# A change to a kernel

A Trainium2 kernel in raw Bass. Each change is traced through the code before it is run; then its result is given, and at the end why.

## The inputs

From the reference program:

~~~python
kernel_name = 'mk_sandwich_d2_jaxref_r8_e1aa6a'
~~~

The reference program's inputs, by name, type and shape:

~~~text
L0_attn_x: float32 [2, 1024, 512]
L0_attn_w_q: float32 [512, 512]
L0_attn_w_k: float32 [512, 512]
L0_attn_w_v: float32 [512, 512]
L0_attn_w_o: float32 [512, 512]
L0_ffn_gate_w: int32 [1376, 512]
L0_ffn_gate_s: float32 [1376, 1]
L0_ffn_up_w: int32 [1376, 512]
L0_ffn_up_s: float32 [1376, 1]
L0_ffn_down_w: int32 [512, 1376]
L0_ffn_down_s: float32 [512, 1]
L1_attn_Wqkv: float32 [512, 544]
L1_attn_Wo: float32 [512, 512]
L1_ffn_W: float32 [512, 512]
L1_ffn_b: float32 [512]
L1_ffn_A: float32 [8, 512, 16]
L1_ffn_B: float32 [8, 16, 512]
L1_ffn_p_scores: float32 [8]
~~~

## The kernel

This version passes the check below. Parts that the changes do not touch are left out, as marked.

~~~python
import itertools
from contextlib import ExitStack
import numpy as np
import concourse.bass as bass
from concourse import mybir
F32 = mybir.dt.float32
F32R = mybir.dt.float32r
BF16 = mybir.dt.bfloat16
I32 = mybir.dt.int32
ALU = mybir.AluOpType
ACT = mybir.ActivationFunctionType
AX = mybir.AxisListType
P = 128
BATCH, SEQ, D = 2, 1024, 512
TOK = BATCH * SEQ
NT = TOK // P
DC = D // P
BLK = 512
NB = TOK // BLK
TB = BLK // P
HEADS, HD = 32, 16
GH = 4
NG = HEADS // GH
ITS = BATCH * NG
HALF = 512
KT = SEQ // P
QT = HALF // P
SCALE = HD ** -0.5
FF = 1376
FT = -(-FF // P)
FLAST = FF - (FT - 1) * P
LN_EPS = 1e-5
ER = 128
# ... lines 34 to 41 left out
GS = GH // SIDES
# ... lines 43 to 55 left out
    if causal:
        out = [out.pop(-1 if n % 2 else 0) for n in range(len(out))]
    return out
def split_product(pe, out, left, right, start, stop):
    pe.matmul(out, left[0], right[0], start=start, stop=False)
# ... lines 61 to 74 stand in the diff
        self.stats = sb(f"stats{tag}", [P, TB, 6], F32)
        self.mv = sb(f"mv{tag}", [P, TB, 2], F32)
        self.rstd = sb(f"rstd{tag}", [P, TB], F32)
        self.tp = ps(f"tp{tag}", [P, 2, DC, P], F32)
        self.loaded = sems("x_loaded")
        self.summed, self.meaned, self.padded, self.rooted, self.inverted, self.normed = (
            sems(n) for n in ("ln_stats", "ln_mean", "ln_var_eps", "ln_root", "ln_rstd", "ln_out"))
        self.turned, self.high_out, self.ready = sems("xn_turned"), sems("xhT_ready"), sems("xT_ready")
    def arrived(self, nb):
        return self.loaded, 16 * (nb + 1)
    def parts(self, nb, c, cols=slice(0, BLK)):
        b = nb % self.buffers
        return self.high[:, b, c, cols], self.low[:, b, c, cols]
def load_block(sp, n, x, nb, free=None):
    if nb:
        sp.wait_ge(n.loaded, 16 * nb)
    if free:
        sp.wait_ge(*free)
    sp.dma_start(n.block(nb), x[BLK * nb:BLK * (nb + 1), :].rearrange("(t p) d -> p t d", p=P)
                 ).then_inc(n.loaded, 16)
def norm_stats(dve, n, nb):
    dve.wait_ge(*n.arrived(nb))
    for i in range(TB):
        dve.bn_stats(n.stats[:, i, :], n.block(nb)[:, i, :]).then_inc(n.summed, 1)
    dve.wait_ge(n.summed, TB * (nb + 1))
    for i in range(TB):
        dve.bn_aggr(n.mv[:, i, :], n.stats[:, i, :]).then_inc(n.meaned, 1)
    dve.wait_ge(n.meaned, TB * (nb + 1))
    dve.tensor_scalar(n.mv[:, :, 1], n.mv[:, :, 1], LN_EPS, None, ALU.add).then_inc(n.padded, 1)
def norm_apply(dve, n, nb):
    dve.wait_ge(n.rooted, nb + 1)
    dve.reciprocal(n.rstd[:, :], n.rstd[:, :]).then_inc(n.inverted, 1)
    dve.wait_ge(n.inverted, nb + 1)
    if nb:
        dve.wait_ge(n.turned, TB * nb)
    for i in range(TB):
        dve.tensor_scalar(n.xn[:, i, :], n.block(nb)[:, i, :], n.mv[:, i, 0:1], n.rstd[:, i:i + 1],
                          ALU.subtract, ALU.mult).then_inc(n.normed, 1)
def norm_vector(dve, n, nb):
    norm_stats(dve, n, nb)
    norm_apply(dve, n, nb)
# ... lines 116 to 142 stand in the diff
        self.raw, self.high, self.low, self.order = {}, {}, {}, list(aps)
        self.aps = aps
        self.chunks = {k: ap.shape[0] // P for k, ap in aps.items()}
        self.loaded = {k: sems(f"{k}_loaded") for k in aps}
        self.high_out, self.ready = sems("weights_high"), sems("weights_ready")
        for k, ap in aps.items():
            shape = [P, ap.shape[0] // P, ap.shape[1]]
            self.raw[k] = (raws or sb)(f"{k}_raw{tag}", shape, F32)
            self.high[k], self.low[k] = (sb(f"{k}_{x}{tag}", shape, F32R) for x in ("high", "low"))
    def load(self, sp):
        for k, ap in self.aps.items():
            sp.dma_start(self.raw[k][:, :, :], ap.rearrange("(c p) e -> p c e", p=P)).then_inc(self.loaded[k], 16)
# ... lines 155 to 159 left out
    def split_high(self, act, keys):
        for k in keys:
            act.wait_ge(self.loaded[k], 16)
            for c in range(self.chunks[k]):
                act.activation(self.high[k][:, c, :], self.raw[k][:, c, :], ACT.Copy).then_inc(self.high_out, 1)
    def split_low(self, dve, keys):
        for k in keys:
            for c in range(self.chunks[k]):
                dve.wait_ge(self.high_out, self.count(k) - self.chunks[k] + c + 1)
                dve.tensor_tensor(self.low[k][:, c, :], self.raw[k][:, c, :], self.high[k][:, c, :].bitcast(F32),
                                  ALU.subtract).then_inc(self.ready, 1)
    def split_piece(self, pool, i):
        k = self.order[0]
        pool.wait_ge(self.loaded[k], 16 * (i + 1))
        pool.tensor_copy(self.high[k][:, i, :], self.raw[k][:, i, :]).then_inc(self.high_out, 1)
        pool.wait_ge(self.high_out, i + 1)
        pool.tensor_tensor(self.low[k][:, i, :], self.raw[k][:, i, :], self.high[k][:, i, :].bitcast(F32),
                           ALU.subtract).then_inc(self.ready, 1)
# ... lines 178 to 184 left out
def store_block(sp, r, n, out, nb):
    sp.wait_ge(r.added, TB * (nb + 1))
    if nb:
        sp.wait_ge(r.stored, 16 * nb)
    sp.dma_start(out[BLK * nb:BLK * (nb + 1), :].rearrange("(t p) d -> p t d", p=P), n.block(nb)
                 ).then_inc(r.stored, 16)
def store_last(sp, r, n, out):
    nb = NB - 1
    sp.wait_ge(r.stored, 16 * nb)
    for i in range(TB):
        sp.wait_ge(r.added, TB * nb + i + 1)
        sp.dma_start(out[BLK * nb + P * i:BLK * nb + P * (i + 1), :], n.block(nb)[:, i, :]).then_inc(r.stored, 16)
    sp.wait_ge(r.stored, 16 * (nb + TB))
class BlockResidual:
    def __init__(self, sb, sems, tag, buffers=1):
        self.y = sb(f"y{tag}", [P, buffers, TB, D], F32)
        self.stats = sb(f"ystats{tag}", [P, TB, 6], F32)
        self.mv = sb(f"ymv{tag}", [P, TB, 2], F32)
        self.rstd = sb(f"yrstd{tag}", [P, TB], F32)
        self.buffers = buffers
        self.summed, self.meaned, self.padded, self.rooted, self.inverted, self.normed, self.added = (
            sems(n) for n in ("y_stats", "y_mean", "y_var_eps", "y_root", "y_rstd", "y_normed", "x_added"))
        self.stored = sems("x_stored")
# ... lines 208 to 221 left out
def block_residual_apply(dve, r, nb):
# ... lines 223 to 225 left out
    for i in range(TB):
        dve.tensor_scalar(r.tile(nb, i), r.tile(nb, i), r.mv[:, i, 0:1], r.rstd[:, i:i + 1],
                          ALU.subtract, ALU.mult).then_inc(r.normed, 1)
def block_residual_add(pool, r, n, nb):
    pool.wait_ge(*n.arrived(nb))
    for i in range(TB):
        pool.wait_ge(r.normed, TB * nb + i + 1)
        x = n.block(nb)[:, i, :]
# ... lines 234 to 247 stand in the diff
        self.vrows = slice(first_v[2], P)
        self.vwide = first_v[3] if self.turned_v else D
        self.vout = late(f"vout{tag}", [P, TB, self.vwide // 2 if self.turned_v else D], F32)
        self.vt = late(f"vt{tag}", [P, BLK], F32) if self.turned_v else None
        self.w = Weights(weights, sems, tag, w_aps, raws)
        self.made, self.vt_out = sems("product_made"), sems("v_rows_ready")
        self.hi_out, self.low_out, self.v_out = sems("part0_ready"), sems("parts_ready"), sems("v_ready")
        self.stored = [sems(f"stored{i}") for i in range(3)]
    def stores(self, u, nb):
        return self.stored[u % 3], 16 * (nb * (self.n_out // 3) + u // 3 + 1)
    def stored_block(self, engine, nb):
# ... lines 259 to 264 stand in the diff
            return self.low_out, nb * self.ns + self.splits.index(u) + 1
        return self.v_out, nb * self.nv + self.vs.index(u) + 1
    def bank_free(self, u, nb):
        ring = 6 if nb < NB - 1 else self.LAST
        if u >= ring:
            return self.taken(u - ring, nb)
        return self.taken(self.n_out + u - ring, nb - 1) if nb else None
    def others_left(self, pe):
        pe.wait_ge(self.n.ready, TB * NB)
# ... lines 274 to 278 left out
    def store(self, sp, nb, u):
        o = self.outputs[u]
        sp.wait_ge(*self.taken(u, nb))
        if u in self.splits:
            s = self.splits.index(u)
            src = self.parts[o[3]:o[3] + o[4], s, :, :].bitcast(F32)
        else:
            s = self.vs.index(u)
            src = self.vout[:, :, :] if o[4] else self.vout[:, s, :].rearrange("p (g c) -> p g c", g=NG)
        if nb or u >= 3:
            sp.wait_ge(*(self.stores(u - 3, nb) if u >= 3 else self.stores(self.n_out + u - 3, nb - 1)))
        sp.dma_start(o[-1](nb, s), src).then_inc(self.stored[u % 3], 16)
    def copy(self, act, nb, u):
        o, bank = self.outputs[u], self.banks[:, self.bank(u, nb), :]
        act.wait_ge(self.made, nb * self.n_out + u + 1)
        if nb:
            act.wait_ge(*self.stores(u, nb - 1))
        if self.turned_v and u == 0:
            if nb:
                act.wait_ge(self.made, nb * self.n_out)
            act.activation(self.vt[self.vrows, :], bank[self.vrows, :], ACT.Copy).then_inc(self.vt_out, 1)
        if u in self.splits:
            rows = slice(o[3], o[3] + o[4])
            act.activation(self.parts[rows, self.splits.index(u), 0, :], bank[rows, :], ACT.Copy,
                           scale=o[5]).then_inc(self.hi_out, 1)
        elif o[4]:
            act.activation(self.vout[:, :, :], bank[:, 0:TB * self.vwide].rearrange(
                "p (t c) -> p t c", t=TB)[:, :, self.vwide // 2:], ACT.Copy).then_inc(self.v_out, 1)
        else:
            act.activation(self.vout[:, self.vs.index(u), :], bank[:, :], ACT.Copy).then_inc(self.v_out, 1)
    def low(self, dve, nb, s):
        u = self.splits[s]
        o = self.outputs[u]
        rows = slice(o[3], o[3] + o[4])
        dve.wait_ge(self.hi_out, nb * self.ns + s + 1)
        dve.scalar_tensor_tensor(out=self.parts[rows, s, 1, :], in0=self.banks[rows, self.bank(u, nb), :], scalar=o[5],
                                 in1=self.parts[rows, s, 0, :].bitcast(F32), op0=ALU.mult, op1=ALU.subtract
                                 ).then_inc(self.low_out, 1)
    def piece(self, pe, nb, u, c):
        o, bank, n, w = self.outputs[u], self.banks[:, self.bank(u, nb), :], self.n, self.w
        if c == 0:
            if nb == 0:
                pe.wait_ge(w.ready, w.count(o[1]))
# ... lines 322 to 328 left out
        if o[4] and u in self.vs:
            ins = pe.transpose(bank[:, c * self.vwide:(c + 1) * self.vwide], self.vt[self.vrows, c * P:(c + 1) * P],
                               self.ident[self.vrows, self.vrows])
        elif u in self.splits:
            ins = split_product(pe, bank, w.parts(o[1], c, slice(o[2], o[2] + P)), n.parts(nb, c), c == 0, c == DC - 1)
        else:
            t = self.vs.index(u)
            ins = split_product(pe, bank, n.parts(nb, c, slice(t * P, (t + 1) * P)),
                                w.parts(o[1], c, slice(o[2], o[2] + o[3])), c == 0, c == DC - 1)
        if c == DC - 1:
            ins.then_inc(self.made, 1)
# ... lines 340 to 352 stand in the diff
            for u in range(self.n_out):
# ... lines 354 to 393 stand in the diff
    top = MAIN + bias_rows
    rows = top + SHIFT
    kh = 1 if causal else GS
    vh = 1 if causal else GH
    ring, n_st = 3, 3
    qst = fixed_sb(f"q_stack{tag}", [P, 3, 2, GS, HALF], F32R)
# ... lines 400 to 425 left out
    TURNS = 2 * ITS
    UNITS = GH * QT
# ... lines 428 to 437 left out
        before = []
# ... lines 439 to 442 left out
    before, units_at = plan_units()
    slot_of, slot_before = [], []
    holder, at = {}, 0
    for n, (t, qt, h) in enumerate(units):
        wide = 2 if key_width(t % 2, qt) > HALF else 1
        at += at % wide
        banks = [(at + j) % 4 for j in range(wide)]
# ... lines 450 to 456 left out
    def step_order(i):
        _, _, _, first, diagonal = steps[i]
# ... lines 459 to 482 left out
    def heads_of(i):
        last = ("mask", 1) if steps[i][4] else ("key",)
# ... lines 485 to 492 left out
    tiles_at, last = quiet + 1, TURNS - 1
# ... lines 494 to 498 left out
    def plan_ahead():
        order, given = [], 0
# ... lines 501 to 519 left out
    def place(t):
        it, half = divmod(t, 2)
        at = slice(SIDE * (it % 2), SIDE * (it % 2) + SIDE)
        cols = slice(SEQ * (it // NG) + HALF * half, SEQ * (it // NG) + HALF * half + HALF)
# ... lines 524 to 526 left out
    with nc.Block() as block:
# ... lines 528 to 538 left out
        def _(sp):
# ... lines 540 to 556 left out
            def fetch(t):
                at, _, _, slot = place(t)
# ... lines 559 to 575 left out
            def spread_inverse(t):
                at, _, _, slot = place(t)
# ... lines 578 to 646 left out
        def _(pool):
# ... lines 648 to 657 left out
            def divide(t):
                _, chunk, cols, slot = place(t)
# ... lines 660 to 716 left out
        def _(act):
            def take_max(t):
# ... lines 719 to 722 left out
                turned = st_ps[0:UNITS, n % n_st, 0:P]
                act.activation(mparts[:, 0, :], turned, ACT.Copy, scale=-1.0).then_inc(m_high, 1)
                act.activation(mrow[:, :], turned, ACT.Copy, scale=-1.0).then_inc(st_used, 1)
            def exps(i):
                first = steps[i][3]
                order = heads_of(i)
# ... lines 729 to 765 left out
        def _(dve):
# ... lines 767 to 833 left out
        def _(pe):
            def row_scores(n, part):
# ... lines 836 to 843 left out
                ins = pe.matmul(s_ps[:, slot_of[n] + part, 0:b - a], qst[at, it % 3, half, h % GS, qt * P:(qt + 1) * P],
# ... lines 845 to 847 left out
            def key_scores(i, h):
# ... lines 849 to 853 left out
                ins = pe.matmul(st_ps[:, n % n_st, first:HALF], kst[at, it % 3, h % kh, kt * P:(kt + 1) * P],
# ... lines 855 to 857 left out
            def mask_keys(i, h, a):
# ... lines 859 to 861 left out
                ins = pe.matmul(st_ps[:, n % n_st, first:first + wide], halves[at, a, :], masks[at, a, 0:wide],
# ... lines 863 to 872 left out
            def values(i, a, b):
                it, half, kt, first, _ = steps[i]
# ... lines 875 to 881 left out
                for h in range(GH):
                    ins = pe.matmul(o_ps[32 * h:32 * h + 32, a:b], vone[:, it % 2, kt, h % vh, :],
# ... lines 884 to 886 left out
            def value_parts(i):
                it, half, kt, first, _ = steps[i]
# ... lines 889 to 909 left out
            for i, (it, half, kt, *_) in enumerate(steps):
# ... lines 911 to 916 left out
                order = step_order(i)
# ... lines 918 to 949 left out
class Output:
    SLOTS = NT // 2
    def __init__(self, sb, load_sb, rest_sb, sems, tag, x, wo_ap, power, first):
        self.x, self.power, self.first = x, power, first
        self.on = sb(f"on{tag}", [P, DC, TOK], F32)
        self.w = Weights(load_sb, sems, tag, {"wo": wo_ap})
        self.xt = load_sb(f"xt{tag}", [P, self.SLOTS, D], F32)
        self.xu = rest_sb(f"xu{tag}", [P, self.SLOTS, D], F32)
        self.onh = sb(f"onhT{tag}", [P, 3, DC, P], F32R)
        self.onl = sb(f"onlT{tag}", [P, 3, DC, P], F32R)
        self.stats = sb(f"ystats{tag}", [P, 4, 6], F32)
        self.mv = sb(f"ymv{tag}", [P, 4, 2], F32)
        self.rstd = sb(f"yrstd{tag}", [P, 4], F32)
        self.shift = sb(f"yshift{tag}", [P, 4], F32)
        self.yn = sb(f"yn{tag}", [P, 2, D], F32)
        self.x_first, self.x_loaded, self.x_last, self.high_out, self.ready, self.made = (sems(n) for n in (
            "x_first_loaded", "x_loaded", "x_last_loaded", "ohT_ready", "oT_ready", "y_made"))
        self.summed, self.meaned, self.padded, self.rooted, self.shifted, self.normed, self.added = (sems(n) for n in (
            "y_stats", "y_mean", "y_var_eps", "y_rstd", "y_shift", "y_normed", "x_added"))
# ... lines 969 to 977 left out
    def load(self, engine, t):
        if t:
            engine.wait_ge(*self.x_in(t - 1))
        engine.dma_start(self.tile(t), self.x[P * t:P * (t + 1), :]).then_inc(self.x_first, 16)
    def load_rest(self, engine):
        for nb, landed in ((NB // 2, self.x_loaded), (NB // 2 + 1, self.x_last)):
            engine.dma_start(self.block(nb), self.x[BLK * nb:BLK * (nb + 1), :].rearrange("(t p) d -> p t d", p=P)
                             ).then_inc(landed, 16)
    def tile_piece(self, pe, t, c, y_ps):
# ... lines 987 to 992 left out
        ins = split_product(pe, y_ps[:, t % 4, :], (self.onh[:, t % 3, c, :], self.onl[:, t % 3, c, :]),
                            self.w.parts("wo", c, slice(0, D)), c == 0, c == DC - 1)
        if c == DC - 1:
            ins.then_inc(self.made, 1)
# ... lines 997 to 1003 left out
    def tile_low(self, dve, t):
# ... lines 1005 to 1007 left out
        dve.tensor_tensor(self.onl[:, t % 3, :, :], self.on[:, :, t * P:(t + 1) * P],
                          self.onh[:, t % 3, :, :].bitcast(F32), ALU.subtract).then_inc(self.ready, 1)
    def tile_stats(self, dve, t, y_ps):
# ... lines 1011 to 1013 left out
        if t >= 4:
            dve.wait_ge(self.normed, t - 3)
# ... lines 1016 to 1018 left out
    def tile_norm(self, dve, t, y_ps):
# ... lines 1020 to 1022 left out
        dve.tensor_scalar(self.yn[:, t % 2, :], y_ps[:, t % 4, :], self.mv[:, t % 4, 0:1],
                          self.rstd[:, t % 4:t % 4 + 1], ALU.subtract, ALU.mult).then_inc(self.normed, 1)
# ... lines 1025 to 1028 left out
    def tile_scale(self, act, t, y_ps):
        act.wait_ge(self.shifted, t - self.first + 1)
        act.wait_ge(self.added, t - 1)
        act.activation(self.yn[:, t % 2, :], y_ps[:, t % 4, :], ACT.Identity, bias=self.shift[:, t % 4:t % 4 + 1],
                       scale=self.rstd[:, t % 4:t % 4 + 1]).then_inc(self.normed, 1)
    def tile_root(self, pool, t):
        pool.wait_ge(self.padded, t + 1)
        if t >= 4:
            pool.wait_ge(self.normed, t - 3)
        pool.tensor_tensor(self.rstd[:, t % 4:t % 4 + 1], self.mv[:, t % 4, 1:2], self.power[:, 0:1], ALU.pow
                           ).then_inc(self.rooted, 1)
    def tile_add(self, pool, t):
        pool.wait_ge(self.normed, t + 1)
# ... lines 1042 to 1044 left out
class Follower:
# ... lines 1046 to 1065 left out
    def norm_tiles(self, act, tiles, out):
        n = self.n
        act.wait_ge(n.inverted, 1)
        for i in tiles:
            act.activation(n.xn[:, i, :], out.tile(i), ACT.Identity, bias=self.shift[:, i:i + 1],
                           scale=n.rstd[:, i:i + 1]).then_inc(n.normed, 1)
# ... lines 1072 to 1086 left out
    def scalar_tile(self, act, t, out):
        if t in (6, 7):
            self.norm_tiles(act, range(2 * t - 12, 2 * t - 10), out)
        if t in (8, 10):
            norm_high(act, self.n, 0, range(t - 8, t - 6))
        if t in self.weights_at:
            self.weights_high(act, self.weights_at.index(t))
    def tensor_tile(self, pe, t):
        if t in (7, 9):
            norm_turn(pe, self.n, self.ident, 0, range(t - 7, t - 5))
# ... lines 1097 to 1104 stand in the diff
        self.n.arrived = lambda nb: (out.added, TB * (nb + 1)) if nb < 2 else (self.n.loaded, 16 * (nb - 1))
        self.shift = slack_sb(f"shift{tag}", [P, TB], F32)
        self.r = BlockResidual(fixed_sb, sems, tag)
        self.y_ps, self.g_ps, self.u_ps = banks[:, 0:TB, :], banks[:, 6, :], banks[:, 7, :]
        self.frows = [P] * (FT - 1) + [FLAST]
        self.scales = []
        for name, shape, ap in (("sg", [P, FT], gate_s), ("su", [P, FT], up_s), ("ds", [P, D], down_s)):
# ... lines 1112 to 1119 left out
        for sb, j0, j1, cols in ((fixed_sb, 0, 2, P), (weights_sb, 2, 8, P), (late_sb, 8, 10, P), (late_sb, 10, 11, FLAST)):
            t = sb(f"wgu{j0}{tag}", [P, j1 - j0, 2, 2, DC, cols], F32R)
            self.gate_up.update({j: (t, j - j0) for j in range(j0, j1)})
        for sb, j0, j1 in ((fixed_sb, 0, 1), (turn_sb, 1, 7), (rest_sb, 7, 11)):
# ... lines 1124 to 1126 left out
        self.kept = sems("x_kept")
        (self.g_made, self.u_made, self.silu_out, self.h_out, self.hh_out, self.hl_out, self.y_made, self.y_scaled,
         self.tile_made) = (sems(k) for k in ("gate", "up", "silu_ready", "h_ready", "h_high", "h_low", "y_made",
                                              "y_scaled", "y_tile_made"))
        self.landed = [sems(f"w_landed{i}") for i in range(4)]
        self.pieces, self.piece_of = [], {}
        def gate_up_piece(j0, j1):
            cols = slice(j0 * P, min(j1 * P, FF))
# ... lines 1135 to 1150 left out
            down_piece(j - 1, j + 1)
        gate_up_piece(10, FT)
        down_piece(9, 10)
        down_piece(10, FT)
        self.ahead = ((0, 1), (2, 3), (4,))
# ... lines 1156 to 1161 stand in the diff
        slot = i % 4
        room = self.land[0:rows, slot, :] if slot < 2 else self.r.y[0:rows, 0, 2 * slot - 4:2 * slot - 2, :].rearrange(
            "p a c -> p (a c)").bitcast(I32)
        return room[:, 0:middle * cols].rearrange("p (m c) -> p m c", m=middle)
    def landed_piece(self, i):
# ... lines 1167 to 1172 left out
    def high(self, act, which):
# ... lines 1174 to 1176 left out
    def low(self, dve, which):
        for i in which:
            dve.wait_ge(self.w_high, i + 1)
            dve.tensor_tensor(self.pieces[i][3], self.landed_piece(i), self.pieces[i][2].bitcast(F32),
                              ALU.subtract).then_inc(self.w_low, 1)
# ... lines 1182 to 1190 left out
    def keep(self, pool, nb, out):
        pool.wait_ge(out.added, TB * (nb + 1))
        if nb > 2:
            pool.wait_ge(self.kept, 16 * (nb - 2))
        pool.dma_start(self.x[BLK * nb:BLK * (nb + 1), :].rearrange("(t p) d -> p t d", p=P), out.block(nb)
                       ).then_inc(self.kept, 16)
# ... lines 1197 to 1203 left out
    def sync(self, sp, out):
# ... lines 1205 to 1207 left out
        for nb in range(NB - 1):
            store_block(sp, r, n, self.x_out, nb)
            if nb + 2 < NB:
                sp.wait_ge(self.kept, 16 * (nb + 1))
                if nb:
                    sp.wait_ge(n.loaded, 16 * nb)
# ... lines 1214 to 1220 stand in the diff
            block_residual_add(pool, self.r, self.n, nb)
    def scalar(self, act, out):
        n, r = self.n, self.r
        act.wait_ge(self.s_loaded, 16 * 3)
        for nb in range(NB):
            for j, k in enumerate(self.frows):
                c = nb * FT + j
                act.wait_ge(self.g_made, c + 1)
                if c:
                    act.wait_ge(self.h_out, c)
                act.activation(self.silu[0:k, :], self.g_ps[0:k, :], ACT.Silu, scale=self.sg[0:k, j:j + 1]
                               ).then_inc(self.silu_out, 1)
                act.wait_ge(self.h_out, c + 1)
                if c >= 2:
# ... lines 1235 to 1237 left out
                    else:
                        act.wait_ge(self.y_made, (FT - 1) * old_nb + old_j + 1)
                act.activation(self.hh[0:k, c % 2, :], self.h[0:k, :], ACT.Copy).then_inc(self.hh_out, 1)
                if nb == 0 and j == 0:
                    act.wait_ge(out.made, NT)
                    act.wait_ge(out.added, NT)
                if nb == 0 and j == 5:
                    act.wait_ge(self.kept, 16 * 2)
                if nb == 0:
# ... lines 1247 to 1257 stand in the diff
        for nb in range(NB):
            for j, k in enumerate(self.frows):
                c = nb * FT + j
                dve.wait_ge(self.u_made, c + 1)
                dve.wait_ge(self.silu_out, c + 1)
                if c:
                    dve.wait_ge(self.hl_out, c)
                dve.scalar_tensor_tensor(out=self.h[0:k, :], in0=self.u_ps[0:k, :], scalar=self.su[0:k, j:j + 1],
                                         in1=self.silu[0:k, :], op0=ALU.mult, op1=ALU.mult).then_inc(self.h_out, 1)
                dve.wait_ge(self.hh_out, c + 1)
                dve.tensor_tensor(self.hl[0:k, c % 2, :], self.h[0:k, :], self.hh[0:k, c % 2, :].bitcast(F32),
                                  ALU.subtract).then_inc(self.hl_out, 1)
                if nb == 0:
                    self.low(dve, self.during.get(j, ()))
                if nb and j == 1:
# ... lines 1273 to 1284 stand in the diff
                dve.wait_ge(self.tile_made, TB * nb + i + 1)
                dve.tensor_tensor(r.tile(nb, i), self.y_ps[:, i, :], self.ds[:, :], ALU.mult).then_inc(self.y_scaled, 1)
# ... lines 1287 to 1292 stand in the diff
            k, c = self.frows[j], nb * FT + j
            t, a = self.down[j]
            if nb == 0:
                pe.wait_ge(self.w_low, self.piece_of["d", j])
            pe.wait_ge(self.hl_out, c + 1)
            if nb and j == 0:
                pe.wait_ge(self.y_scaled, TB * nb)
            if nb == 0 and j == 0:
                pe.wait_ge(out.normed, NT)
            for i in range(TB):
                cols = slice(i * P, (i + 1) * P)
                ins = split_product(pe, self.y_ps[:, i, :], (self.hh[0:k, c % 2, cols], self.hl[0:k, c % 2, cols]),
                                    (t[0:k, a, 0, :], t[0:k, a, 1, :]), j == 0, j == FT - 1)
                if j == FT - 1:
                    ins.then_inc(self.tile_made, 1)
            if j < FT - 1:
                ins.then_inc(self.y_made, 1)
        for nb in range(NB):
            pe.wait_ge(n.ready, TB * (nb + 1))
            for j, k in enumerate(self.frows):
                c = nb * FT + j
                t, a = self.gate_up[j]
                for g, bank, old, made in ((0, self.g_ps, self.silu_out, self.g_made), (1, self.u_ps, self.h_out, self.u_made)):
                    if c:
                        pe.wait_ge(old, c)
                    if nb == 0:
                        pe.wait_ge(self.w_low, self.piece_of["gu", j])
                    for d in range(DC):
# ... lines 1321 to 1333 stand in the diff
                 ident, w_ap, b_ap, a_ap, bm_ap, p_ap):
        self.x_out, self.ident = x_out, ident
        tp = banks[:, 4:6, :].rearrange("p b (c q) -> p b c q", c=DC)
        self.n = Norm(fixed_sb, lambda *_: tp, sems, tag, x=out.block, small_sb=slack_sb)
# ... lines 1338 to 1345 left out
        self.r = BlockResidual(late_sb, sems, tag, buffers=2)
# ... lines 1347 to 1354 left out
        (self.c_loaded, self.u_made, self.u_scaled, self.uh_out, self.u_out, self.z_made, self.m_made, self.z_out,
         self.m_out) = (sems(k) for k in ("bias_loaded", "u_made", "u_scaled", "uh_ready", "uT_ready", "z_made", "m_made",
# ... lines 1357 to 1367 left out
    def sync_first(self, sp, out):
        sp.wait_ge(out.w.ready, out.w.total)
# ... lines 1370 to 1372 left out
        for nb in range(NB - 1):
# ... lines 1374 to 1376 left out
        for nb in range(NB):
            block_residual_add(pool, self.r, self.n, nb)
    def scalar(self, act, out):
# ... lines 1380 to 1382 left out
        for nb in range(NB):
            act.wait_ge(self.u_made, nb + 1)
# ... lines 1385 to 1439 left out
        for nb in range(NB):
# ... lines 1441 to 1466 left out
    def tensor(self, pe, out):
        n, w = self.n, self.w
        for nb in range(NB):
            pe.wait_ge(n.ready, TB * (nb + 1))
            if nb:
                pe.wait_ge(self.u_scaled, nb)
            else:
                pe.wait_ge(w.ready, w.count("a"))
            for c in range(DC):
                ins = split_product(pe, self.u_ps[:, :], w.parts("a", c, slice(0, ER)), n.parts(nb, c),
                                    c == 0, c == DC - 1)
            ins.then_inc(self.u_made, 1)
            if nb == 0:
                pe.wait_ge(w.ready, w.count("bm"))
                pe.wait_ge(out.normed, NT)
            for i in range(TB):
                t = TB * nb + i
                cols = slice(i * P, (i + 1) * P)
                if t >= 2:
                    pe.wait_ge(self.z_out, t - 1)
                for c in range(DC):
                    ins = split_product(pe, self.z_ps[:, t % 2, :], n.parts(nb, c, cols),
                                        w.parts("w", c, slice(0, D)), c == 0, c == DC - 1)
                ins.then_inc(self.z_made, 1)
# ... lines 1491 to 1493 left out
                split_product(pe, self.m_ps[:, t % 2, :], (self.uh[:, nb % 2, cols], self.ul[:, nb % 2, cols]),
                              w.parts("bm", 0, slice(0, D)), True, True).then_inc(self.m_made, 1)
                if i in (1, 2) and nb < NB - 1:
                    norm_turn(pe, n, self.ident, nb + 1, range(2 * i - 2, 2 * i))
def build(nc, x, w_q, w_k, w_v, w_o, gate_w, gate_s, up_w, up_s, down_w, down_s, wqkv, wo1, w1, b1, a1, bm1,
          p1, ident_in, ramp_in, halves_in, masks_in, power_in, fixed_k, bias_q_in, out):
    with ExitStack() as whole:
        xs = [x] + [nc.dram_tensor(f"x{k}", (TOK, D), F32, kind="Internal").ap() for k in range(1, 3)] + [out]
        ident = whole.enter_context(nc.sbuf_tensor("ident", [P, P], F32))
        halves = whole.enter_context(nc.sbuf_tensor("halves", [P, 2, P], BF16))
        masks = whole.enter_context(nc.sbuf_tensor("masks", [P, 2, P], BF16))
        power = whole.enter_context(nc.sbuf_tensor("power", [P, TB], F32))
        turns = [nc.dram_tensor(f"turns{l}", (2 * ITS, GH, 2, HD, HALF), F32, kind="Internal").ap() for l in range(2)]
        inverses = [nc.dram_tensor(f"inverses{l}", (2 * ITS, GH, HALF), F32, kind="Internal").ap() for l in range(2)]
        q_parts = [nc.dram_tensor(f"q_parts{l}", (2, ITS, GH * HD, SEQ), F32, kind="Internal").ap() for l in range(2)]
        k_parts = [nc.dram_tensor("k_parts0", (2, ITS, GH * HD, SEQ), F32, kind="Internal").ap(),
                   nc.dram_tensor("k_parts1", (2, BATCH, HD, SEQ), F32, kind="Internal").ap()]
        bias_copy = nc.dram_tensor("bias_copy", (NG, SIDES, ALIBI, 2, GS * HALF), F32, kind="Internal").ap()
        v_rows = [nc.dram_tensor("v_rows0", (ITS, P, KT, GH * HD), F32, kind="Internal").ap(),
                  nc.dram_tensor("v_rows1", (BATCH, P, KT, HD), F32, kind="Internal").ap()]
# ... lines 1514 to 1531 left out
        def phase():
# ... lines 1533 to 1535 left out
            def sb(name, shape, dt):
                return ctx.enter_context(nc.sbuf_tensor(name, shape, dt))
            def ps(name, shape, dt):
                return ctx.enter_context(nc.psum_tensor(name, shape, dt))
            def sems(name):
                mine.append(nc.alloc_semaphore(f"{name}_{number}"))
# ... lines 1542 to 1546 left out
            return ctx, sb, ps, sems
        out0 = [("split", "q", j * P, 0, P, SCALE, store_parts(q_parts[0], j)) for j in range(DC)]
# ... lines 1549 to 1551 left out
        out1 = [("split", "qkv", kv, P - 2 * HD, HD, 1.0, store_k1)]
        out1 += [("split", "qkv", j * P, 0, P, SCALE, store_parts(q_parts[1], j)) for j in range(DC)]
        out1 += [("v", "qkv", P - 2 * HD, 2 * HD, True, store_v1)]
        copied = [(bias_copy.rearrange("g u r f t -> (g u r f) t"), bias_q_in)]
        def memory(at):
            def sb(name, shape, dt):
                t = nc.alloc_sbuf_tensor_at(name, shape, dt, offset=sb.end)
                sb.end += -(-int(np.prod(shape[1:])) * (2 if dt == BF16 else 4) // 32) * 32
# ... lines 1560 to 1565 stand in the diff
                v = q_parts[layer].rearrange("c i (u j d) (f t) -> c i u d f j t", u=SIDES, d=HD, f=2)
                return v[c, it, u]
            def heads_k(c, it, u):
                if layer:
                    return k_parts[1][c, one(it // NG)].rearrange("b d (j t) -> (b d) j t", j=1)
                v = k_parts[0].rearrange("c i (u j d) t -> c i u d j t", u=SIDES, d=HD)
                return v[c, one(it), u].rearrange("i d j t -> (i d) j t")
            def v_of(it):
                return v_rows[layer][one(it // NG if layer else it)].rearrange("i p k c -> (i p) k c")
            def bias_q(it, u):
                return bias_copy[it % NG, u].rearrange("r f (j t) -> r f j t", j=GS)
            ctx, sb, ps, sems = phase()
# ... lines 1578 to 1595 stand in the diff
                ramp = nc.alloc_sbuf_tensor_at(f"ramp{tag}", [P, SEQ], F32, offset=nc.sbuf_usable_end // 32 * 32 - 4 * SEQ) if layer else None
                consts = [(ramp[:, :], ramp_in)] if layer else [(ident[:, :], ident_in), (halves[:, :, :], halves_in),
                                                                (masks[:, :, :], masks_in), (power[:, :], power_in)]
# ... lines 1599 to 1605 stand in the diff
                                                 late_at, early_at + 4 * NT // 2 * D)):
                    assert region.end <= end, (region.end, end)
                attention(nc, fixed_sb, steps_sb, turn_sb, named(tag), tag, banks, layer == 1, proj, heads_q, heads_k, v_of,
                          out_stage, following, turns[layer], inverses[layer], ident, ramp, halves, masks, fixed_k, bias_q,
                          consts, () if layer else copied)
def shape_constants():
# ... lines 1612 to 1614 left out
    def parts(a):
        high = rounded(a)
        return [high, rounded(a.astype(np.float32) - high)]
    later = np.arange(P)[None, :] > np.arange(P)[:, None]
# ... lines 1619 to 1663 left out
~~~

## The check

Each version is built for the chip and then run in the instruction-level simulator with its race detector on. The run must end, and the outputs must be finite and agree with the reference within bounds. A version can fail by a data race, a semaphore race, a deadlock, NaN or inf, wrong values, a read of memory that it has not written, or a refusal by the build. The simulator fills memory that was never written with NaN and refuses most reads of bytes that still belong to an earlier tile.

## Change 1, to the kernel above

~~~diff
--- before.py
+++ after.py
@@ -61,14 +61,15 @@
     pe.matmul(out, left[0], right[1], start=False, stop=False)
     return pe.matmul(out, left[1], right[0], start=False, stop=stop)
 class Norm:
-    def __init__(self, sb, ps, sems, tag, buffers=2, blocks=2, x=None, xn_sb=None, small_sb=None):
+    def __init__(self, sb, ps, sems, tag, buffers=2, blocks=2, x=None, xn_sb=None, small_sb=None,
+                 high_sb=None):
         if x is None:
             self.x = sb(f"x{tag}", [P, blocks, TB, D], F32)
             self.block = lambda nb: self.x[:, nb % blocks, :, :]
         else:
             self.block = x
         self.xn = (xn_sb or sb)(f"xn{tag}", [P, TB, D], F32)
-        self.high = sb(f"xhT{tag}", [P, buffers, DC, BLK], F32R)
+        self.high = (high_sb or sb)(f"xhT{tag}", [P, buffers, DC, BLK], F32R)
         self.low = sb(f"xlT{tag}", [P, buffers, DC, BLK], F32R)
         self.buffers = buffers
         sb = small_sb or sb
@@ -116,27 +117,30 @@
 def norm_root(act, n, nb):
     act.wait_ge(n.padded, nb + 1)
     act.activation(n.rstd[:, :], n.mv[:, :, 1], ACT.Sqrt).then_inc(n.rooted, 1)
-def norm_turn(pe, n, ident, nb, tiles=range(TB)):
+def norm_turn(pe, n, ident, nb, tiles=range(TB), tp=None):
+    tp = n.tp if tp is None else tp
     for i in tiles:
         t = TB * nb + i
         pe.wait_ge(n.normed, t + 1)
         if t >= 2:
             pe.wait_ge(n.ready, t - 1)
         for c in range(DC):
-            ins = pe.transpose(n.tp[:, i % 2, c, :], n.xn[:, i, c * P:(c + 1) * P], ident[:, :])
+            ins = pe.transpose(tp[:, i % 2, c, :], n.xn[:, i, c * P:(c + 1) * P], ident[:, :])
         ins.then_inc(n.turned, 1)
-def norm_high(act, n, nb, tiles=range(TB)):
+def norm_high(act, n, nb, tiles=range(TB), tp=None):
+    tp = n.tp if tp is None else tp
     for i in tiles:
         t = TB * nb + i
         act.wait_ge(n.turned, t + 1)
-        act.activation(n.high[:, nb % n.buffers, :, i * P:(i + 1) * P], n.tp[:, i % 2, :, :],
+        act.activation(n.high[:, nb % n.buffers, :, i * P:(i + 1) * P], tp[:, i % 2, :, :],
                        ACT.Copy).then_inc(n.high_out, 1)
-def norm_low(dve, n, nb, tiles=range(TB)):
+def norm_low(dve, n, nb, tiles=range(TB), tp=None):
+    tp = n.tp if tp is None else tp
     for i in tiles:
         t = TB * nb + i
         dve.wait_ge(n.high_out, t + 1)
         cols = slice(i * P, (i + 1) * P)
-        dve.tensor_tensor(n.low[:, nb % n.buffers, :, cols], n.tp[:, i % 2, :, :],
+        dve.tensor_tensor(n.low[:, nb % n.buffers, :, cols], tp[:, i % 2, :, :],
                           n.high[:, nb % n.buffers, :, cols].bitcast(F32), ALU.subtract).then_inc(n.ready, 1)
 class Weights:
     def __init__(self, sb, sems, tag, aps, raws=None):
@@ -234,14 +238,16 @@
         pool.tensor_tensor(x, x, r.tile(nb, i), ALU.add).then_inc(r.added, 1)
 class Project:
     LAST = 3
-    def __init__(self, weights, early, late, sems, tag, banks, raws, x, ident, w_aps, outputs):
+    def __init__(self, weights, early, late, sems, tag, banks, raws, x, ident, w_aps, outputs, high_sb=None, xn_sb=None):
         self.x, self.ident, self.outputs, self.banks = x, ident, outputs, banks
         self.n_out = len(outputs)
         self.splits = [u for u, o in enumerate(outputs) if o[0] == "split"]
         self.vs = [u for u, o in enumerate(outputs) if o[0] == "v"]
         self.ns, self.nv = len(self.splits), len(self.vs)
         assert self.splits == list(range(self.ns)) and self.vs and self.n_out % 3 == 0
-        self.n = Norm(early, lambda *_: banks[:, 0:2, :].rearrange("p b (c q) -> p b c q", c=DC), sems, tag)
+        self.n = Norm(early, lambda *_: banks[:, 0:2, :].rearrange("p b (c q) -> p b c q", c=DC), sems, tag,
+                      high_sb=high_sb, xn_sb=xn_sb)
+        self.head = high_sb is not None
         self.parts = late(f"parts{tag}", [P, self.ns, 2, BLK], F32R)
         first_v = outputs[self.vs[0]]
         self.turned_v = first_v[4]
@@ -259,6 +265,8 @@
         for u in range(self.n_out - 3, self.n_out):
             engine.wait_ge(*self.stores(u, nb))
     def bank(self, u, nb):
+        if self.head and nb == 0:
+            return 2 + (u + 2) % 6
         return 2 + u % 6 if nb < NB - 1 else 8 - self.LAST + u % self.LAST
     def taken(self, u, nb):
         if u in self.splits:
@@ -340,13 +348,37 @@
     def product(self, pe, nb, u):
         for c in range(DC):
             self.piece(pe, nb, u, c)
+    def sync_block(self, sp, nb):
+        if nb + 2 < NB:
+            load_block(sp, self.n, self.x, nb + 2, (self.n.normed, TB * (nb + 1)))
+    def scalar_block(self, act, nb):
+        norm_root(act, self.n, nb + 1)
+        for u in range(0, 4):
+            self.copy(act, nb, u)
+        norm_high(act, self.n, nb + 1)
+        for u in range(4, self.n_out):
+            self.copy(act, nb, u)
+    def vector_block(self, dve, nb):
+        norm_vector(dve, self.n, nb + 1)
+        for s in range(0, 4):
+            self.low(dve, nb, s)
+        norm_low(dve, self.n, nb + 1)
+        for s in range(4, self.ns):
+            self.low(dve, nb, s)
+    def tensor_block(self, pe, nb):
+        pe.wait_ge(self.n.ready, TB * (nb + 1))
+        for u in range(0, 4):
+            self.product(pe, nb, u)
+        norm_turn(pe, self.n, self.ident, nb + 1)
+        for u in range(4, self.n_out):
+            self.product(pe, nb, u)
     def sync(self, sp, load_more):
-        load_block(sp, self.n, self.x, 0)
-        self.w.load(sp)
-        load_block(sp, self.n, self.x, 1)
-        for nb in range(NB - 1):
-            if nb + 2 < NB:
-                load_block(sp, self.n, self.x, nb + 2, (self.n.normed, TB * (nb + 1)))
+        if not self.head:
+            load_block(sp, self.n, self.x, 0)
+            self.w.load(sp)
+            load_block(sp, self.n, self.x, 1)
+        for nb in range(1 if self.head else 0, NB - 1):
+            self.sync_block(sp, nb)
             if nb == NB // BATCH:
                 self.stored_block(sp, nb - 1)
                 load_more()
@@ -354,40 +386,27 @@
                 self.store(sp, nb, u)
     def scalar(self, act):
         n, w = self.n, self.w
-        norm_root(act, n, 0)
-        w.split_high(act, w.order[:1])
-        norm_high(act, n, 0)
-        w.split_high(act, w.order[1:])
-        for nb in range(NB - 1):
-            norm_root(act, n, nb + 1)
-            for u in range(0, 4):
-                self.copy(act, nb, u)
-            norm_high(act, n, nb + 1)
-            for u in range(4, self.n_out):
-                self.copy(act, nb, u)
+        if not self.head:
+            norm_root(act, n, 0)
+            w.split_high(act, w.order[:1])
+            norm_high(act, n, 0)
+            w.split_high(act, w.order[1:])
+        for nb in range(1 if self.head else 0, NB - 1):
+            self.scalar_block(act, nb)
     def vector(self, dve):
         n, w = self.n, self.w
-        norm_vector(dve, n, 0)
-        w.split_low(dve, w.order[:1])
-        norm_low(dve, n, 0)
-        w.split_low(dve, w.order[1:])
-        for nb in range(NB - 1):
-            norm_vector(dve, n, nb + 1)
-            for s in range(0, 4):
-                self.low(dve, nb, s)
-            norm_low(dve, n, nb + 1)
-            for s in range(4, self.ns):
-                self.low(dve, nb, s)
+        if not self.head:
+            norm_vector(dve, n, 0)
+            w.split_low(dve, w.order[:1])
+            norm_low(dve, n, 0)
+            w.split_low(dve, w.order[1:])
+        for nb in range(1 if self.head else 0, NB - 1):
+            self.vector_block(dve, nb)
     def tensor(self, pe):
-        n = self.n
-        norm_turn(pe, n, self.ident, 0)
-        for nb in range(NB - 1):
-            pe.wait_ge(n.ready, TB * (nb + 1))
-            for u in range(0, 4):
-                self.product(pe, nb, u)
-            norm_turn(pe, n, self.ident, nb + 1)
-            for u in range(4, self.n_out):
-                self.product(pe, nb, u)
+        if not self.head:
+            norm_turn(pe, self.n, self.ident, 0)
+        for nb in range(1 if self.head else 0, NB - 1):
+            self.tensor_block(pe, nb)
 def attention(nc, fixed_sb, step_sb, turn_sb, sems, tag, banks, causal, proj, qparts, kparts, vrows, out, nxt, turns,
               inverses, ident, ramp, halves, masks, fixed_k, bias_q, constants, copies):
     bias_rows = ALIBI if causal else 0
@@ -1097,8 +1116,8 @@
 class Gated(Follower):
     weights_at = 9, 11, 13
     def __init__(self, probs_sb, fixed_sb, slack_sb, turn_sb, late_sb, weights_sb, rest_sb, sems, tag, banks, out, x, x_out,
-                 ident, gate_w, gate_s, up_w, up_s, down_w, down_s):
-        self.x, self.x_out, self.ident = x, x_out, ident
+                 ident, gate_w, gate_s, up_w, up_s, down_w, down_s, then):
+        self.x, self.x_out, self.ident, self.then = x, x_out, ident, then
         tp = banks[:, 4:6, :].rearrange("p b (c q) -> p b c q", c=DC)
         self.n = Norm(fixed_sb, lambda *_: tp, sems, tag, buffers=1, x=lambda nb: out.block(nb % 2), xn_sb=probs_sb,
                       small_sb=slack_sb)
@@ -1156,6 +1175,8 @@
         self.during = {0: (5, 6), 1: (7, 8), 2: (9, 10), 3: (11, 12), 4: (13, 14), 5: (15, 16), 6: (17, 18), 7: (19,),
                        8: (20,)}
         assert len(self.pieces) == 21
+    def later(self, nb):
+        return (self.n, nb + 1) if nb < NB - 1 else (self.then.n, 0)
     def landing(self, i):
         src, columns, high, _ = self.pieces[i]
         rows, middle, cols = src.shape
@@ -1214,7 +1235,19 @@
                 sp.wait_ge(r.stored, 16 * (nb + 1))
                 sp.dma_start(n.block(nb + 2), self.x[BLK * (nb + 2):BLK * (nb + 3), :].rearrange("(t p) d -> p t d", p=P)
                              ).then_inc(n.loaded, 16)
+        then, last = self.then, NB - 1
+        sp.wait_ge(self.y_made, (FT - 1) * last + 3)
+        sp.wait_ge(r.stored, 16)
+        load_block(sp, then.n, then.x, 0)
+        sp.wait_ge(self.u_made, FT * last + 6)
+        then.w.load(sp)
+        sp.wait_ge(self.y_made, (FT - 1) * last + 5)
+        sp.wait_ge(r.stored, 16 * 2)
+        load_block(sp, then.n, then.x, 1)
         store_last(sp, r, n, self.x_out)
+        then.sync_block(sp, 0)
+        for u in range(then.n_out):
+            then.store(sp, 0, u)
     def gpsimd(self, pool, out):
         self.keep(pool, 3, out)
         for nb in range(NB):
@@ -1247,11 +1280,13 @@
                     self.high(act, self.during.get(j, ()))
                 if nb and j == 1:
                     block_residual_root(act, r, nb - 1)
-                if nb < NB - 1 and j == 6:
-                    norm_root(act, n, nb + 1)
-            if nb < NB - 1:
-                norm_high(act, n, nb + 1)
+                if j == (6 if nb < NB - 1 else 8):
+                    norm_root(act, *self.later(nb))
+            if nb == NB - 1:
+                self.then.w.split_high(act, self.then.w.order)
+            norm_high(act, *self.later(nb), tp=n.tp)
         block_residual_root(act, r, NB - 1)
+        self.then.scalar_block(act, 0)
     def vector(self, dve, out):
         n, r = self.n, self.r
         dve.wait_ge(self.s_loaded, 16 * 3)
@@ -1273,12 +1308,14 @@
                     block_residual_stats(dve, r, nb - 1, lambda i: None)
                 if nb and j == 2:
                     block_residual_apply(dve, r, nb - 1)
-                if nb < NB - 1 and j == 6:
-                    norm_stats(dve, n, nb + 1)
-                if nb < NB - 1 and j == 8:
-                    norm_apply(dve, n, nb + 1)
-            if nb < NB - 1:
-                norm_low(dve, n, nb + 1)
+                if j == (6 if nb < NB - 1 else 8):
+                    norm_stats(dve, *self.later(nb))
+                if j == (8 if nb < NB - 1 else 9):
+                    dve.wait_ge(n.turned, TB * (nb + 1))
+                    norm_apply(dve, *self.later(nb))
+            if nb == NB - 1:
+                self.then.w.split_low(dve, self.then.w.order)
+            norm_low(dve, *self.later(nb), tp=n.tp)
             if nb:
                 dve.wait_ge(r.added, TB * nb)
             for i in range(TB):
@@ -1287,6 +1324,7 @@
             dve.wait_ge(self.y_scaled, TB * (nb + 1))
         block_residual_stats(dve, r, NB - 1, lambda i: None)
         block_residual_apply(dve, r, NB - 1)
+        self.then.vector_block(dve, 0)
     def tensor(self, pe, out):
         n = self.n
         def down(nb, j):
@@ -1321,13 +1359,23 @@
                         ins = split_product(pe, bank[0:k, :], (t[:, a, g, 0, d, 0:k], t[:, a, g, 1, d, 0:k]),
                                             n.parts(nb, d), d == 0, d == DC - 1)
                     ins.then_inc(made, 1)
-                if j == FT - 1 and nb < NB - 1:
-                    norm_turn(pe, n, self.ident, nb + 1, range(0, 2))
+                if j == FT - 1:
+                    norm_turn(pe, self.later(nb)[0], self.ident, self.later(nb)[1], range(0, 2), n.tp)
                 if j:
                     down(nb, j - 1)
-            if nb < NB - 1:
-                norm_turn(pe, n, self.ident, nb + 1, range(2, TB))
+            norm_turn(pe, self.later(nb)[0], self.ident, self.later(nb)[1], range(2, TB), n.tp)
             down(nb, FT - 1)
+        pe.wait_ge(n.ready, TB * NB)
+        pe.wait_ge(self.silu_out, FT * NB)
+        pe.wait_ge(self.h_out, FT * NB)
+        then = self.then
+        pe.wait_ge(then.n.ready, TB)
+        for u in range(0, 4):
+            then.product(pe, 0, u)
+        pe.wait_ge(self.y_scaled, TB * NB)
+        norm_turn(pe, then.n, self.ident, 1)
+        for u in range(4, then.n_out):
+            then.product(pe, 0, u)
 class Adapter(Follower):
     weights_at = 11, 13, 14
     def __init__(self, probs_sb, fixed_sb, slack_sb, turn_sb, late_sb, weights_sb, rest_sb, sems, tag, banks, out, x, x_out,
@@ -1560,6 +1608,19 @@
                 return t
             sb.end = at
             return sb
+        def kept(name):
+            return nc.alloc_semaphore(f"{name}_F")
+        base = -(-nc.sbuf_base // 32) * 32
+        banks = whole.enter_context(nc.psum_tensor("banks", [P, 8, HALF], F32))
+        weights_at, late_at, early_at, fixed_at = (base + k for k in (0, 49408, 90368, 147968))
+        assert fixed_at + 61600 <= nc.sbuf_usable_end
+        turn_at = early_at + 3 * GH * HALF * 4
+        slack_at = fixed_at - 8416
+        later, tokens = memory(weights_at), memory(turn_at)
+        highs, normed = memory(early_at), memory(early_at + 16 * D * 2)
+        proj1 = Project(later, tokens, memory(late_at), kept, "F", banks, later, xs[2], ident, {"qkv": wqkv}, out1,
+                        high_sb=highs, xn_sb=normed)
+        assert highs.end <= early_at + 16 * D * 2 and normed.end <= turn_at and tokens.end <= fixed_at and later.end <= late_at
         for layer in range(2):
             tag = "BG"[layer]
             def heads_q(c, it, u):
@@ -1578,18 +1639,11 @@
             with ctx:
                 def named(letter):
                     return lambda name: sems(f"{name}_{letter}")
-                base = -(-nc.sbuf_base // 32) * 32
-                banks = ps(f"banks{tag}", [P, 8, HALF], F32)
-                weights_at, late_at, early_at, fixed_at = (base + k for k in (0, 49408, 90368, 147968))
-                assert fixed_at + 61600 <= nc.sbuf_usable_end
                 fixed_sb = memory(fixed_at)
                 raws, steps_sb = memory(fixed_at), memory(early_at)
-                turn_at = early_at + 3 * GH * HALF * 4
-                slack_at = fixed_at - 8416
                 turn_sb = memory(turn_at)
-                weights = ({"q": w_q, "k": w_k, "v": w_v}, {"qkv": wqkv})[layer]
-                proj = Project(memory(weights_at), memory(early_at), memory(late_at), named("AF"[layer]), "AF"[layer], banks, raws,
-                               xs[2 * layer], ident, weights, (out0, out1)[layer])
+                proj = proj1 if layer else Project(memory(weights_at), memory(early_at), memory(late_at), named("A"), "A", banks,
+                                                   raws, xs[0], ident, {"q": w_q, "k": w_k, "v": w_v}, out0)
                 probs_sb = memory(early_at)
                 out_stage = Output(memory(weights_at), memory(late_at), probs_sb, named("CH"[layer]), "CH"[layer], xs[2 * layer],
                                    (w_o, wo1)[layer], power, TILES_AHEAD)
@@ -1599,7 +1653,7 @@
                 regions = [probs_sb] + [memory(at) for at in (fixed_at, slack_at, turn_at, late_at, weights_at, early_at)]
                 if layer == 0:
                     following = Gated(*regions, named("D"), "D", banks, out_stage, xs[1], xs[2], ident, gate_w, gate_s, up_w,
-                                      up_s, down_w, down_s)
+                                      up_s, down_w, down_s, proj1)
                 else:
                     following = Adapter(*regions, named("I"), "I", banks, out_stage, None, xs[3], ident, w1, b1, a1, bm1, p1)
                 for region, end in zip(regions, (turn_at, nc.sbuf_usable_end, fixed_at, slack_at, early_at - 4 * NT // 2 * D,
~~~

### Trace

1. Hunks in order.
- `Norm`: optional `high_sb` for `high`.
- `norm_turn/high/low`: optional `tp` PSUM view.
- `Project.__init__`: `high_sb`, `xn_sb`, `head`.
- `bank`: head block 0 uses `2 + (u + 2) % 6`.
- `sync/scalar/vector/tensor_block` factored out; head skips the prologue and nb=0.
- `Gated`: `then`, `later(nb)`.
- `Gated.sync`: loads `then.n` blocks 0 and 1 and `then.w`, stores `then` block 0.
- `Gated.scalar/vector/tensor`: normalise `then` block 0 during nb=3 through banks 4,5, then run `then` block 0.
- `build`: `banks` global; `proj1` at fixed offsets with `kept` semaphores.

2. Layout of `proj1`, offsets from `base`, bytes per partition. `early_at`=90368, `turn_at`=90368+3·4·512·4=114944, `slack_at`=139552, `fixed_at`=147968.
- `tokens`: x 2·4·512·4=16384 at 114944..131328 (block 0 to 123136); `low` 2·4·512·4=16384 at 131328..147712; stats 96, mv 32, rstd 32 end at 147872 ≤ 147968.
- `highs`: 16384 = 16·512·2, 90368..106752. `normed`: 8192, ending at 114944 = `turn_at`. Both asserts hold with equality.
- `later`: raw, high, low of `wqkv`, 4·width·4 each; a width of 544 gives 26112 ≤ 49408.
- `late`: parts 5·2·512·4=20480, 49408..69888; vout 4·16·4=256; vt 2048, ending at 72192.

3. What Gated holds there.
- `gate_up` j 2..7 in `weights_sb`: 6·2·2·4·128·4=49152 at 0. j 8,9 in `late_sb`: 16384 at 49408, then j 10: 16·96·4=6144, ending at 71936.
- `down` j 1..6 in `turn_sb`: 6·2·512·4=24576 = 114944..139520, with j at 114944+4096(j−1), provided it comes first there.
- `down` 7..10 in `rest_sb` at `early_at`: 16384, exactly `then.high`. Gated `xn` in `probs_sb` follows `xu` (16384), so 106752..114944 is exactly `then.xn`.
- The allocation order (lines 1112-1126) is partly left out.

4. Does the load of `then` block 0 overwrite live `down` weights? It covers j=1,2. `y_made` rises once per `down` with j<10, so down(3,j) gives 31+j. The wait `y_made ≥ 10·3+3=33` is down(3,2), the last reader. Block 1 covers j=3,4 and waits for 35 = down(3,4). MATMULs complete in program order (the Trainium skill, PSUM page), so both waits cover the earlier reads. The DRAM source `xs[2]` is Gated's `x_out`; `r.stored ≥ 16` and `≥ 32` cover blocks 0 and 1, each store being chained behind the previous one.

5. `then.w.load` overwrites `gate_up` j=2,3 with raw (0..8704; each j is 8192). `u_made ≥ 33+6=39` is up(3,5). High and low reach 26112, so j ≤ 5 (to 32768), and they are written after `loaded`, which follows that wait. Covered for any total up to 32768.

6. `then.stats/mv/rstd` sit at 147712..147872, inside slack (139552..147968). The first write is `bn_stats` at nb=3, j=8. Gated's last use of its own stats is nb=2, j=6..8. Gated's slack tensors shown (stats, mv, rstd, shift) are small and start at 139552; further slack tensors are in left-out lines.

7. `then.xn` written by `norm_apply` at j=9 aliases Gated `xn`, last read by `norm_turn(n,3)`. The new `dve.wait_ge(n.turned, TB*(nb+1))`=16 closes it. For nb=0..2 the wait duplicates the one inside `norm_apply`.

8. `then.high` buffer 0 is 90368..98560, that is `down` j=7,8. Does `norm_high(then.n,0)` overwrite weights still read? ACT runs it after its j loop and waits `turned ≥ 1`. PE order at j=10: gate, up, `norm_turn` tiles 0,1, down(3,9). down(3,8) ran at j=9, before the transposes that raise `turned`, so buffer 0 is free. j=9,10 lie in buffer 1, written by `norm_high(then.n,1)` after `turned ≥ 5`, which PE raises after down(3,10). The split at the buffer boundary holds.

9. `then.low` buffer 0 is 131328..139520, `down` j=5,6, done long before `high_out`. Buffer 1 (139520..147712) covers Gated's slack stats and is written only in `vector_block(0)`.

10. Banks 4,5 as `tp` for `then` block 0. The prior users are Gated's block-3 turns, and `pe.wait_ge(n.ready, TB*(nb+1))`=16 at the top of nb=3 frees them. Tiles 2,3 wait `then.n.ready ≥ 1, 2`. Deadlock test: ACT j=10 needs `g_made` 44 and `y_made` for c−2 = down(3,8), both issued by PE ahead of its blocked point, and `h_out` 44, which DVE raises behind `u_made` 44, also issued by PE ahead of that point. DVE `split_low` needs ACT `split_high`, which precedes `norm_high`; then `norm_low` releases PE. `then.rooted` (ACT j=8) needs `padded` (DVE j=8, after `hl_out`, whose `hh` copy ACT issues before the root). No cycle forms.

11. Head products, `n_out`=6, ns=5: u=0..5 go to banks 4,5,6,7,2,3. Banks 4,5 are freed by `then.n.ready ≥ 4`; banks 6,7 by `silu_out`, `h_out ≥ 44`. Banks 0..3 are `y_ps`; `y_scaled ≥ 16` precedes `norm_turn(then.n,1)` into banks 0,1 and u=4,5 into 2,3.

12. `copy` writes parts and vt over `gate_up` 8..10. It waits `made ≥ u+1`, raised by PE after every Gated matmul.

13. Does `bank_free` match the shifted banks at nb=1? With ring 6 and `n_out` 6, `bank_free(u,1)` returns `taken(u,0)`. But nb=1 uses bank 2+u, and nb=0 put output u in bank 2+(u+2)%6. Bank 2 at nb=1 (u=0) was used by u=4 of nb=0, while the wait names `taken(0,0)`. The wait names the wrong user. It is harmless only if nb=0 finishes before nb=1 starts. All nb=0 work is issued in the Gated routines of layer 0; nb=1 runs in the layer-1 `attention` call under its own `with nc.Block()`. The layers already reuse the same SBUF offsets across that boundary with per-phase semaphores, which requires an ordering there. The phase-end code (lines 1533-1546) is left out, so this ordering rests on that boundary. At nb=1, `pe.wait_ge(n.ready, 8)` alone would not order it, since `low(0,4)` follows `norm_low`.

14. SP tail. `store_last` ends with `r.stored ≥ 16·(3+4)`=112. `sync_block(0)` loads block 2 into slot 0 after `loaded ≥ 32` and `normed ≥ 4`; its source is already stored. Stores u=0..5 wait on `taken`. Their completion is awaited only in layer 1 (`stores(...)` at nb=1) on `kept` semaphores that no phase clears, so the counts carry over. Parts, vout and vt are rewritten only after `act.wait_ge(*self.stores(u, nb-1))`. `loaded` goes 16, 32, 48, 64, each load chained behind the previous.

15. Layer-1 start. SP at nb=1 loads block 3 after `normed ≥ 8`, and DVE `norm_vector(n,2)` waits `loaded ≥ 48`. The counts equal those of the unshifted loop. The new `bitcast` and PSUM operands have the same dtypes and engines as before, with one PSUM input per DVE op. Whether early layer-1 attention loads land on `tokens` before the projection ends is decided in left-out lines; `proj1.low` ends below `fixed_at`.

16. Weighing. The main printed overlays are closed by matching counts, such as 33, 35, 39, `turned` 16 and `y_scaled` 16. No fault is certain. The riskiest new access is `norm_high(then.n,0)` over `down` j=7,8, closed by `act.wait_ge(n.turned, t + 1)` behind down(3,8). Next come the mismatched `bank_free` at nb=1, which depends on the block boundary, and the unseen slack contents. If anything fails, a data race is the likeliest form. The forecast is a pass.

Verdict before the run: it passes the check (chance of passing: 62 in 100).

### Result

The version passed the check.

## Why change 1 passed

A near version failed with a data race:

~~~text
RaceCondition: Single-core race (core 0)
WRITE(xnF_50) without proper synchronization with prior op READ(wd7D_118) which is PE instruction #6428, but this WRITE is only synchronized with PE instructions through #6416.
Prior Instruction I-15759 :  PE Matmult out=[dt.float32@banks_set+1536:[[4096, 128], [1, 512]]] in=[dt.float32r@wd7D_118_set+1024:[[4096, 128], [1, 512]], dt.float32r@hlD_110_set+896:[[1024, 128], [1, 128]]] start_tensor_calc=False stop_tensor_calc=False tile_size=(128, 128) tile_position=(0, 0)  update:S[y_made_D_1]++1
[cut]
~~~

From that version to this one:

~~~diff
--- before.py
+++ after.py
@@ -1618,8 +1618,8 @@
         slack_at = fixed_at - 8416
         later, tokens = memory(weights_at), memory(turn_at)
-        highs = memory(early_at)
+        highs, normed = memory(early_at), memory(early_at + 16 * D * 2)
         proj1 = Project(later, tokens, memory(late_at), kept, "F", banks, later, xs[2], ident, {"qkv": wqkv}, out1,
-                        high_sb=highs, xn_sb=highs)
-        assert highs.end <= turn_at and tokens.end <= fixed_at and later.end <= late_at
+                        high_sb=highs, xn_sb=normed)
+        assert highs.end <= early_at + 16 * D * 2 and normed.end <= turn_at and tokens.end <= fixed_at and later.end <= late_at
         for layer in range(2):
             tag = "BG"[layer]
~~~

The tightest place is the overlay of `proj1` on Gated's `down` weights. `wd7` holds j=7..10 in 16384 bytes from `early_at`, taking its offset from a partly left-out allocation. `Norm` allocates `xn` before `high`, so with `xn_sb=highs` the near version put `xnF` on the first 8192 bytes, which are j=7 and 8.

The message fits. `wd7D_118_set+1024` is j=8, `banks_set+1536` is tile 3, and `hlD_110_set+896` with the `y_made` update is the last matmul of `down(3, 8)`. The message is cut before the writer, but the only printed code that writes `xnF` is DVE's `norm_apply`, first at j=9. Its latest PE wait, `dve.wait_ge(self.u_made, c + 1)`, reaches only up(3,9). PE issues `down(3, 8)` after that: 4·3 = 12 matmuls, and 6428 − 6416 = 12.

`normed = memory(early_at + 16 * D * 2)` moves `xnF` past `wd7` onto Gated's own `xn`, whose last reads are covered by `dve.wait_ge(n.turned, TB * (nb + 1))`. `high` buffer 0 now covers j=7,8, behind `act.wait_ge(n.turned, t + 1)`, raised after `down(3, 8)`.

The rule is that a write over reused bytes must be ordered after their earlier readers, here by a wait. The message enforces it and the offsets come from the code. The in-order completion of matmuls comes from the Trainium skill, "PSUM — Partial Sum Buffer".

The `bank_free` mismatch at nb=1 stands in the passing version. No race was reported, likely because of the block boundary. Chip behaviour: not run.

The trace in hindsight. Steps 7 and 8 decided it: `xn` on Gated's `xn` behind `turned` 16, and `high` buffer 0 on `down` j=7,8 behind `down(3, 8)`. Step 14 is false in one point: `store` waits on `self.stores(u - 3, nb)` when `u >= 3`, so SP already awaits stores u=0..2 of block 0 in `Gated.sync`, and only u=3..5 are first awaited in layer 1. In step 9, "only" holds within Gated alone: block 3 writes `low` buffer 1 again in layer 1. Neither point changes the result.

Steps 3, 6, 13 and 15 rested on left-out lines: the allocation order, the slack contents, the phase end and the attention loads. The wait for c−2 in step 10 is also partly left out. The width 544 in steps 2 and 5 comes from the printed input `L1_attn_Wqkv`. The pass settles these doubts for the simulator run only. The near message confirms step 3's 16384 bytes for `wd7` (row of 4096 elements). Step 16 ranked `high` as riskiest; the near version raced on the same bytes through `xn`.

To carry over. When the next stage's buffers are overlaid at fixed offsets on weights still in use, compute each tensor's byte range from the allocation order. Then check, buffer by buffer, that the first writer waits on a count raised after the last matmul that reads that buffer's range, especially where `down` lags one trip behind gate and up.
